# A change to a kernel

A Trainium2 kernel in raw Bass. Each change is traced through the code before it is run; then its result is given, and at the end why.

## The inputs

From the reference program:

~~~python
kernel_name = 'mk_decoder_postln_d1_seqx_r8_62f0ae'
~~~

The reference program's inputs, by name, type and shape:

~~~text
x: float32 [2, 256, 128]
ctx_1024: float32 [2, 512, 128]
L0_attn_w_qkv: float32 [384, 128]
L0_attn_w_out: float32 [128, 128]
L0_attn_q_norm_w: float32 [8]
L0_attn_k_norm_w: float32 [8]
L0_xattn_Wq_c: float32 [128, 128]
L0_xattn_bq_c: float32 [128]
L0_xattn_Wk_s: float32 [128, 128]
L0_xattn_bk_s: float32 [128]
L0_xattn_Wv_s: float32 [128, 128]
L0_xattn_bv_s: float32 [128]
L0_xattn_Wq_s: float32 [128, 128]
L0_xattn_bq_s: float32 [128]
L0_xattn_Wk_c: float32 [128, 128]
L0_xattn_bk_c: float32 [128]
L0_xattn_Wv_c: float32 [128, 128]
L0_xattn_bv_c: float32 [128]
L0_xattn_Wg: float32 [128, 256]
L0_xattn_bg: float32 [128]
L0_ffn_router_scale: float32 [128]
L0_ffn_router_w: float32 [128, 8]
L0_ffn_gating_w: float32 [8, 2, 256, 128]
L0_ffn_linear_w: float32 [8, 256, 128]
L0_ffn_per_expert_scale: float32 [8]
~~~

## The kernel

This version passes the check below. Parts that the changes do not touch are left out, as marked.

~~~python
from contextlib import ExitStack
import concourse.bass as bass
from concourse import mybir
F32 = mybir.dt.float32
BF16 = mybir.dt.bfloat16
U16 = mybir.dt.uint16
U32 = mybir.dt.uint32
ALU = mybir.AluOpType
ACT = mybir.ActivationFunctionType
AX = mybir.AxisListType
P = 128
B, T, C = 2, 256, 128
H, D = 16, 8
L = 512
E, HID = 8, 256
N = B * T
NT = N // P
HT = HID // P
M = B * H
BLOCKS = 3
PIECES = 3
LOWEST = -1e30
Q_PIECE = (0, 1, 2, 0, 1, 0)
K_PIECE = (0, 0, 0, 1, 1, 2)
CF = {"ident": (0, 128), "cos": (128, 384), "sin": (384, 640), "mean8": (640, 768), "pair": (768, 832)}
CB = {"ident": (0, 128), "mask": (128, 256), "sel_expert": (256, 256 + E * P)}
WX = ["Wq_c", "Wk_s", "Wv_s", "Wq_s", "Wk_c", "Wv_c", "Wg_c", "Wg_s"]
SM = {"bq_c": 0, "bk_s": 1, "bv_s": 2, "bq_s": 3, "bk_c": 4, "bv_c": 5, "bg": 6, "q_norm": 7, "k_norm": 8,
      "router_scale": 9, "router_w": 10, "expert_scale": 18}
SMW = 26
def post_norm_decoder(nc, xT, x_tok, ctxT, w_qkv, w_out, w_x, small, gating, linear, const_f, const_b, out):
    ctx = ExitStack()
    def sb(name, shape, dt=F32):
        return ctx.enter_context(nc.sbuf_tensor(name, shape, dt))
    def sem(name):
        return ctx.enter_context(nc.semaphore(name))
    with ctx:
# ... lines 38 to 50 left out
        warm = sb("warm", [P, 512], BF16)
        def constf(name):
            return cf[:, CF[name][0]:CF[name][1]]
        def constb(name, rows=P):
            return cb[0:rows, CB[name][0]:CB[name][1]]
        def wx(name):
            return wx_s[:, WX.index(name), :]
        def smcol(name, n=1):
            return sm_s[:, SM[name]:SM[name] + n]
        ident = constf("ident")
        identb = constb("ident")
        sel_expert = constb("sel_expert", PIECES * E).rearrange("r (e m) -> r e m", e=E)
        cos = constf("cos").rearrange("p (o t) -> p o t", o=1)
        sin = constf("sin").rearrange("p (o t) -> p o t", o=1)
        arena = sb("arena", [P, 7 * 2 * N])
        at = [0]
        def later(n):
            at[0] += n
            assert at[0] <= 7 * 2 * N
            return arena[:, at[0] - n:at[0]]
        def early(i):
            return arena[:, i * 2 * N:(i + 1) * 2 * N].rearrange("p (i n) -> p i n", i=2)
        sq, lnms, rstd, rot_c, rot_s, rot, qkn = (early(i) for i in range(7))
        res = sb("res", [P, 2, N])
        piece = sb("piece", [P, 2, PIECES, N], BF16)
        Q6 = sb("Q6", [P, H, N], BF16)
        K6 = sb("K6", [P, H // 2, N], BF16)
        V9 = sb("V9", [P, NT, H, D + 1])
        nmax = sb("nmax", [P, M, 2])
        probs = sb("probs", [P, 4, BLOCKS * P])
        probsT = sb("probsT", [P, 4, BLOCKS * P])
        rsum = sb("rsum", [P, B, 2, H])
        attn = sb("attn", [P, NT, H, D])
        attnT = sb("attnT", [P, N])
        qscale = sb("qscale", [P, 1])
        pre = sb("pre", [P, 3, NT, C])
        stats = sb("stats", [P, 3, NT, 6])
        mv = sb("mv", [P, 3, NT, 2])
        lnv = sb("lnv", [P, 3, NT])
# ... lines 90 to 98 left out
        QcT = sb("QcT", [P, N])
        KcT = sb("KcT", [P, N])
        Vc = sb("Vc", [P, NT, C])
        nm1 = sb("nm1", [P, NT])
        sum1 = sb("sum1", [P, NT])
        r1 = sb("r1", [P, NT])
        P1 = sb("P1", [P, B, 2, L])
        P1n = sb("P1n", [P, B, 2, L])
        P2 = sb("P2", [P, B, 4, T])
        gd = sb("gd", [P, B, T])
        mixT = sb("mixT", [P, B, T])
        PT1 = later(2048).rearrange("p (b k q) -> p b k q", b=B, k=4)
        nm2 = sb("nm2", [P, 8])
        sum2 = sb("sum2", [P, 8])
        r2 = sb("r2", [P, 8])
        pair_r = sb("pair_r", [P, 8, 64])
        PT2 = later(1024).rearrange("p (b k q) -> p b k q", b=B, k=2)
# ... lines 116 to 134 left out
        lower = sb("lower", [P, E, E])
# ... lines 136 to 146 left out
        psum = ctx.enter_context(nc.psum_tensor("psum", [P, 8, 512], F32))
        banks = [psum[:, i, :] for i in range(8)]
        XBANKS = ((6, 0, 1), (7, 2, 3))
        FBANKS = (4, 5, 0)
        SPREAD, DOWN = 6, (1, 2)
        def bk(b, i):
            return banks[XBANKS[b]["ABC".index(i)]]
        def score_bank(m):
            return banks[m % 4 if m < H else 2 + m % 2]
        def trans_bank(m):
            return banks[4 + m % 2]
        qs = nc.dram_tensor("q_pieces", [H, PIECES, D, N], BF16).ap()
        ks = nc.dram_tensor("k_rows", [H, len(K_PIECE), D, N], BF16).ap()
        names = """in_x in_wqkv in_small in_cf in_cb in_ctx in_wx in_xtok in_wout in_gat in_lin
            zeroed_q zeroed_k zeroed_v consts eps
            proj vproj sq_done ms_done rs_done rot_done qkn_done p0 p1 p2 r1d r2d q_saved k_saved q6_in k6_in vp_done
            ctx_mm ctx_ev s_done max_done exp_done t_mm t_done_v t_done_a pv_done attn_done attnT_mm attnT_done
            wout_done pre_done mv_done rsln_done xn_done x2n_done xt_mm xt_done x2t_mm x2t_done
            qkc_mm qkc_done vc_mm vc_done s1_mm nm1_done exp1_done p1n_done pt1_mm pt1_done
            s2_mm nm2_done exp2_done pair_done pt2_mm pt2_done c2s_mm s2c_mm c2s_done s2c_done gate_mm eg_done gate_read mix_done
            mix_mm rw_done v2_done rr2_done logit_mm logit_done ex_done comb_done combT_mm combT_done bc_mm x2c_done warm_ready
            gates_mm gl_done act_done out_mm y_ready stored chain_v chain_a chain_p""".split()
        S = {n: sem(n) for n in names}
        SCALE = float(D) ** -0.5
        XSCALE = float(C) ** -0.5
        def transposed(m):
            return (S["t_done_a"], m // 4 + 1) if m % 4 == 3 else (S["t_done_v"], m - m // 4 + 1)
        block = ctx.enter_context(nc.Block())
        @block.sync
        def _(sp):
# ... lines 177 to 186 left out
            for odd in range(2):
                src = qs.rearrange("(p o) n d t -> o (n d) p t", o=2)[odd]
                for at, n in q_rows:
                    r0 = 64 * odd + at * D
                    sp.dma_start(Q6[r0:r0 + n * D, odd:H:2, :], src[0:n * D]).then_inc(S["q6_in"], 16)
            sp.wait_ge(S["k6_in"], 2 * 16)
            sp.dma_start(x_s[:, :, :], x_tok).then_inc(S["in_xtok"], 16)
# ... lines 194 to 202 left out
        def _(pool):
            chain = [0]
            def link(ins):
                chain[0] += 1
                ins.then_inc(S["chain_p"], 1)
                pool.wait_ge(S["chain_p"], chain[0])
            nc.gpsimd.memset(eps_rms[:, :], 1e-6)
            nc.gpsimd.memset(eps_ln[:, :], 1e-5).then_inc(S["eps"], 1)
            nc.gpsimd.memset(K6[:, :, :].bitcast(U32), 0).then_inc(S["zeroed_k"], 1)
            nc.gpsimd.memset(V9[:, :, :, :], 1.0).then_inc(S["zeroed_v"], 1)
            link(nc.gpsimd.memset(lower[:, :, :], 0.0))
            nc.gpsimd.affine_select(out=lower[:, :, :], in_=lower[:, :, :], compare_op=ALU.is_ge, fill=1.0, base=0,
                                    pattern=[[-1, E], [1, E]], channel_multiplier=0).then_inc(S["consts"], 1)
            pool.wait_ge(S["p0"], 2)
            nc.gpsimd.tensor_tensor(res[:, 1, :], qkn[:, 1, :], piece[:, 1, 0, :], ALU.subtract).then_inc(S["r2d"], 1)
            pool.wait_ge(S["p1"], 2)
            pool.wait_ge(S["r2d"], 1)
            nc.gpsimd.tensor_tensor(piece[:, 1, 2, :], res[:, 1, :], piece[:, 1, 1, :], ALU.subtract).then_inc(S["r2d"], 1)
        @block.scalar
        def _(act):
            chain = [0]
            def link(ins):
                chain[0] += 1
                ins.then_inc(S["chain_a"], 1)
                act.wait_ge(S["chain_a"], chain[0])
            A = nc.scalar.activation
# ... lines 229 to 235 left out
            for i in range(2):
                act.wait_ge(S["proj"], 1 + 2 * i)
                A(sq[:, i, :], banks[2 * i], ACT.Square).then_inc(S["sq_done"], 1)
            for i in range(2):
                act.wait_ge(S["ms_done"], i + 1)
                link(A(lnms[:, i, :], banks[5 + i], ACT.Ln, bias=eps_rms[:, :]))
                A(rstd[:, i, :], lnms[:, i, :], ACT.Exp, scale=-0.5).then_inc(S["rs_done"], 1)
            act.wait_ge(S["qkn_done"], 1)
            A(piece[:, 0, 0, :], qkn[:, 0, :], ACT.Copy).then_inc(S["p0"], 1)
            act.wait_ge(S["qkn_done"], 2)
            A(piece[:, 1, 0, :], qkn[:, 1, :], ACT.Copy).then_inc(S["p0"], 1)
            def save_k(n):
                for row, p in enumerate(K_PIECE):
                    if p == n:
                        act.dma_start(ks[:, row], piece[:, 1, n, :]).then_inc(S["k_saved"], 16)
# ... lines 251 to 262 left out
            for odd in range(2):
                src = ks.rearrange("(p o) n d t -> o (n d) p t", o=2)[odd]
                act.dma_start(K6[64 * odd:64 * odd + len(K_PIECE) * D, :, :], src).then_inc(S["k6_in"], 16)
            act.wait_ge(S["ctx_mm"], 1)
            A(KsT[:, 0, :], banks[0], ACT.Identity, bias=smcol("bk_s")).then_inc(S["ctx_ev"], 1)
            act.wait_ge(S["ctx_mm"], 2)
            A(KsT[:, 1, :], banks[1], ACT.Identity, bias=smcol("bk_s")).then_inc(S["ctx_ev"], 1)
            act.wait_ge(S["ctx_mm"], 5)
            A(Vs[:, 0:4, :], banks[4].rearrange("p (t c) -> p t c", t=4), ACT.Copy).then_inc(S["ctx_ev"], 1)
            act.wait_ge(S["ctx_mm"], 6)
            A(Vs[:, 4:8, :], banks[5].rearrange("p (t c) -> p t c", t=4), ACT.Copy).then_inc(S["ctx_ev"], 1)
            def exps(m):
                act.wait_ge(S["max_done"], m + 1)
                if m >= 4:
                    act.wait_ge(S["t_mm"], m - 3)
                A(probs[:, m % 4, 0:T], score_bank(m)[:, 0:T], ACT.Exp, bias=nmax[:, m, 1:2])
                A(probs[:, m % 4, T:T + P], score_bank(m)[:, T:T + P], ACT.Exp, bias=nmax[:, m, 0:1]).then_inc(S["exp_done"], 1)
            def trans_out(m):
                act.wait_ge(S["t_mm"], m + 1)
                if m >= 4:
                    act.wait_ge(S["pv_done"], m - 3)
                A(probsT[:, m % 4, :], trans_bank(m)[:, 0:BLOCKS * P], ACT.Copy).then_inc(S["t_done_a"], 1)
            def heads(first, last):
                for m in range(first, last):
                    if m < M:
                        exps(m)
                    if m >= 2 and (m - 2) % 4 == 3:
                        trans_out(m - 2)
            def rs_norm(i, b):
                act.wait_ge(S["mv_done"], 2 * i + b + 1)
                link(A(lnv[:, i, 2 * b:2 * b + 2], mv[:, i, 2 * b:2 * b + 2, 1], ACT.Ln, bias=eps_ln[:, :]))
                A(rs_ln[:, i, 2 * b:2 * b + 2], lnv[:, i, 2 * b:2 * b + 2], ACT.Exp, scale=-0.5).then_inc(S["rsln_done"], 1)
            def v_out(b):
                act.wait_ge(S["vc_mm"], b + 1)
                A(Vc[:, 2 * b:2 * b + 2, :], bk(b, "B")[:, 0:T].rearrange("p (t c) -> p t c", t=2), ACT.Copy).then_inc(S["vc_done"], 1)
            def exp1(b):
                for t in (2 * b, 2 * b + 1):
                    act.wait_ge(S["nm1_done"], t + 1)
                    A(P1[:, b, t % 2, :], bk(b, "CB"[t % 2]), ACT.Exp, bias=nm1[:, t:t + 1], accum_out=sum1[:, t:t + 1]).then_inc(S["exp1_done"], 1)
            def exp2(b, half):
                for s in (2 * half, 2 * half + 1):
                    t = 4 * b + s
                    act.wait_ge(S["nm2_done"], 2 * b + half + 1)
                    A(P2[:, b, s, :], bk(b, "AC"[s // 2])[:, (s % 2) * T:(s % 2 + 1) * T], ACT.Exp, bias=nm2[:, t:t + 1],
                      accum_out=sum2[:, t:t + 1]).then_inc(S["exp2_done"], 1)
            def pt1_out(b):
                for t in (2 * b, 2 * b + 1):
                    act.wait_ge(S["pt1_mm"], t + 1)
                    A(PT1[:, b, :, (t % 2) * P:(t % 2 + 1) * P], bk(b, "BA"[t % 2]).rearrange("p (k q) -> p k q", k=4),
                      ACT.Copy).then_inc(S["pt1_done"], 1)
            def gate_exp(b):
                act.wait_ge(S["gate_mm"], b + 1)
                A(eg[:, b * T:(b + 1) * T], bk(b, "C")[:, 0:T], ACT.Exp, scale=-1.0, bias=nbg[:, :]).then_inc(S["eg_done"], 1)
            def c2s_out(b):
                act.wait_ge(S["c2s_mm"], b + 1)
                A(c2s[:, b * T:(b + 1) * T], bk(b, "B")[:, 0:T], ACT.Identity, bias=smcol("bv_s")).then_inc(S["c2s_done"], 1)
            def rms2(b):
                t2 = slice(2 * b, 2 * b + 2)
                act.wait_ge(S["v2_done"], b + 1)
                link(A(lnms2[:, t2], ms2[:, t2], ACT.Ln, bias=eps_rms[:, :]))
                A(rr2[:, t2], lnms2[:, t2], ACT.Exp, scale=-0.5).then_inc(S["rr2_done"], 1)
            def route(b):
                act.wait_ge(S["logit_done"], b + 1)
                A(ex[:, 2 * b:2 * b + 2, :], shift[:, 2 * b:2 * b + 2, :], ACT.Exp).then_inc(S["ex_done"], 1)
            def gelus(n):
                act.wait_ge(S["gates_mm"], n + 1)
                if n >= 4:
                    act.wait_ge(S["act_done"], n - 3)
                A(gl[:, n % 4, :], banks[FBANKS[n % 3]][:, 0:T], ACT.Gelu_apprx_tanh).then_inc(S["gl_done"], 1)
            heads(0, 21)
            rs_norm(0, 0)
            heads(21, 24)
            v_out(0)
            heads(24, 26)
            exp1(0)
            heads(26, 27)
            exp2(0, 0)
            heads(27, 28)
            exp2(0, 1)
            heads(28, 29)
            pt1_out(0)
            heads(29, M + 2)
            c2s_out(0)
            rs_norm(0, 1)
            gate_exp(0)
            v_out(1)
            rs_norm(1, 0)
            exp1(1)
            rms2(0)
            exp2(1, 0)
# ... lines 353 to 371 left out
        def _(dve):
            chain = [0]
            def link(ins):
                chain[0] += 1
                ins.then_inc(S["chain_v"], 1)
                dve.wait_ge(S["chain_v"], chain[0])
            V = nc.vector
            V.memset(warm[:, :], 0.0).then_inc(S["warm_ready"], 1)
            V.memset(Q6[:, :, :].bitcast(U32), 0).then_inc(S["zeroed_q"], 1)
            dve.wait_ge(S["in_small"], 16)
            V.tensor_scalar(nbg[:, :], smcol("bg"), -1.0, None, ALU.mult)
            link(V.tensor_scalar(qscale[:, :], smcol("q_norm"), SCALE, None, ALU.mult))
            V.tensor_scalar(rw[:, :], smcol("router_w", E), smcol("router_scale"), XSCALE, ALU.mult, ALU.mult).then_inc(S["rw_done"], 1)
            dve.wait_ge(S["in_cf"], 16)
            for i in range(2):
# ... lines 387 to 392 left out
            for i, w in enumerate((qscale[:, :], smcol("k_norm"))):
                dve.wait_ge(S["rs_done"], i + 1)
                dve.wait_ge(S["rot_done"], i + 1)
                V.scalar_tensor_tensor(out=qkn[:, i, :], in0=rot[:, i, :], scalar=w, in1=rstd[:, i, :],
                                       op0=ALU.mult, op1=ALU.mult).then_inc(S["qkn_done"], 1)
            dve.wait_ge(S["p0"], 1)
            dve.wait_ge(S["qkn_done"], 1)
            V.tensor_tensor(res[:, 0, :], qkn[:, 0, :], piece[:, 0, 0, :], ALU.subtract).then_inc(S["r1d"], 1)
            dve.wait_ge(S["vproj"], 1)
            dve.wait_ge(S["zeroed_v"], 1)
            V.tensor_copy(V9[:, :, :, 0:D].rearrange("p t h d -> p (t h) d"),
                          banks[4].rearrange("p (n d) -> p n d", d=D)).then_inc(S["vp_done"], 1)
            dve.wait_ge(S["p1"], 1)
            dve.wait_ge(S["r1d"], 1)
            V.tensor_tensor(piece[:, 0, 2, :], res[:, 0, :], piece[:, 0, 1, :], ALU.subtract).then_inc(S["p2"], 1)
            for b in range(B):
                dve.wait_ge(S["ctx_mm"], 3 + b)
                V.tensor_scalar(QsT[:, b, :], banks[2 + b], smcol("bq_s"), XSCALE, ALU.add, ALU.mult).then_inc(S["ctx_ev"], 1)
            def maxes(m):
                dve.wait_ge(S["s_done"], m + 1)
                V.tensor_reduce(nmax[:, m, 1:2], score_bank(m)[:, 0:T], AX.X, ALU.max, negate=True)
                V.tensor_reduce(nmax[:, m, 0:1], score_bank(m)[:, T:T + P], AX.X, ALU.max, negate=True).then_inc(S["max_done"], 1)
            def trans_out(m):
                dve.wait_ge(S["t_mm"], m + 1)
                if m >= 4:
                    dve.wait_ge(S["pv_done"], m - 3)
                V.tensor_copy(probsT[:, m % 4, :], trans_bank(m)[:, 0:BLOCKS * P]).then_inc(S["t_done_v"], 1)
            def heads(first, last):
                for m in range(first, last):
                    if m < M:
                        maxes(m)
                    if m >= 2 and (m - 2) % 4 != 3:
                        trans_out(m - 2)
            def attn_norm(b):
                dve.wait_ge(S["pv_done"], H * (b + 1))
                acc = banks[6 + b][:, 0:2 * H * (D + 1)].rearrange("p (n d) -> p n d", d=D + 1)
                r = rsum[:, b, :, :].rearrange("p t (h o) -> p (t h) o", o=1)
                link(V.reciprocal(r, acc[:, :, D:D + 1]))
                V.tensor_tensor(attn[:, 2 * b:2 * b + 2, :, :].rearrange("p t h d -> p (t h) d"), acc[:, :, 0:D],
                                r.broadcast_to([P, 2 * H, D]), ALU.mult).then_inc(S["attn_done"], 1)
            def attnT_out(b):
                dve.wait_ge(S["attnT_mm"], b + 1)
                V.tensor_copy(attnT[:, b * T:(b + 1) * T], bk(b, "B")[:, 0:T]).then_inc(S["attnT_done"], 1)
            def norm_in(i, b, psum, other, mm, count):
                t2 = slice(2 * b, 2 * b + 2)
                dve.wait_ge(S[mm], count)
                link(V.tensor_tensor(pre[:, i, t2, :], psum, other[:, t2, :], ALU.add))
                for t in (2 * b, 2 * b + 1):
                    ins = V.bn_stats(stats[:, i, t, :], pre[:, i, t, :])
                link(ins)
                for t in (2 * b, 2 * b + 1):
                    ins = V.bn_aggr(mv[:, i, t, :], stats[:, i, t, :])
                ins.then_inc(S["mv_done"], 1)
            def norm_out(i, b, dst, done):
                dve.wait_ge(S["rsln_done"], 2 * i + b + 1)
                dve.wait_ge(S["mv_done"], 2 * i + b + 1)
                for t in (2 * b, 2 * b + 1):
                    V.tensor_scalar(dst[:, t, :], pre[:, i, t, :], mv[:, i, t, 0:1], rs_ln[:, i, t:t + 1],
                                    ALU.subtract, ALU.mult).then_inc(S[done], 1)
            def v2(b):
                t2 = slice(2 * b, 2 * b + 2)
                dve.wait_ge(S["rsln_done"], 2 + b + 1)
                link(V.tensor_tensor(lnms2b[:, t2], mv[:, 1, t2, 1], rs_ln[:, 1, t2], ALU.mult))
                V.tensor_tensor(ms2[:, t2], lnms2b[:, t2], rs_ln[:, 1, t2], ALU.mult).then_inc(S["v2_done"], 1)
            def xT_out(i, b):
                dst = (x1T, x2T)[i]
                dve.wait_ge(S[("xt_mm", "x2t_mm")[i]], b + 1)
                V.tensor_copy(dst[:, b * T:(b + 1) * T], bk(b, "A")[:, 0:T]).then_inc(S[("xt_done", "x2t_done")[i]], 1)
            def qk_out(b):
                dve.wait_ge(S["qkc_mm"], b + 1)
                c = slice(b * T, (b + 1) * T)
                V.tensor_scalar(QcT[:, c], bk(b, "A")[:, 0:T], smcol("bq_c"), XSCALE, ALU.add, ALU.mult)
                V.tensor_scalar(KcT[:, c], bk(b, "A")[:, T:2 * T], smcol("bk_c"), None, ALU.add).then_inc(S["qkc_done"], 1)
            def max1(b):
                for t in (2 * b, 2 * b + 1):
                    dve.wait_ge(S["s1_mm"], t + 1)
                    V.tensor_reduce(nm1[:, t:t + 1], bk(b, "CB"[t % 2]), AX.X, ALU.max, negate=True).then_inc(S["nm1_done"], 1)
            def max2(b, s):
                dve.wait_ge(S["s2_mm"], 2 * b + s + 1)
                V.tensor_reduce(nm2[:, 4 * b + 2 * s:4 * b + 2 * s + 2], bk(b, "AC"[s]).rearrange("p (h k) -> p h k", h=2),
                                AX.X, ALU.max, negate=True).then_inc(S["nm2_done"], 1)
            def p1_norm(b):
                for t in (2 * b, 2 * b + 1):
                    dve.wait_ge(S["exp1_done"], t + 1)
                    link(V.reciprocal(r1[:, t:t + 1], sum1[:, t:t + 1]))
                    V.tensor_scalar(P1n[:, b, t % 2, :], P1[:, b, t % 2, :], r1[:, t:t + 1], None, ALU.mult).then_inc(S["p1n_done"], 1)
            def pairs(b):
                dve.wait_ge(S["exp2_done"], 4 * (b + 1))
                link(V.reciprocal(r2[:, 4 * b:4 * b + 4], sum2[:, 4 * b:4 * b + 4]))
                for s in range(4):
                    t = 4 * b + s
                    ins = V.tensor_scalar(pair_r[:, t, :], constf("pair"), r2[:, t:t + 1], None, ALU.mult)
                ins.then_inc(S["pair_done"], 1)
            def pt2_out(b):
                dve.wait_ge(S["pt2_mm"], b + 1)
                V.tensor_copy(PT2[:, b, :, :], bk(b, "C").rearrange("p (k q) -> p k q", k=2)).then_inc(S["pt2_done"], 1)
            def s2c_out(b):
                c = slice(b * T, (b + 1) * T)
                dve.wait_ge(S["s2c_mm"], b + 1)
                V.tensor_scalar(s2c[:, c], bk(b, "A")[:, 0:T], smcol("bv_c"), None, ALU.add).then_inc(S["s2c_done"], 1)
                dve.wait_ge(S["s2c_done"], b + 1)
                dve.wait_ge(S["c2s_done"], b + 1)
                link(V.tensor_tensor(diff[:, c], c2s[:, c], s2c[:, c], ALU.subtract))
            def mix(b):
                c = slice(b * T, (b + 1) * T)
                dve.wait_ge(S["eg_done"], b + 1)
                link(V.tensor_scalar(eg1[:, c], eg[:, c], 1.0, None, ALU.add))
                link(V.reciprocal(gate[:, c], eg1[:, c]))
                link(V.tensor_tensor(gd[:, b, :], gate[:, c], diff[:, c], ALU.mult))
                V.tensor_tensor(mixT[:, b, :], gd[:, b, :], s2c[:, c], ALU.add).then_inc(S["mix_done"], 1)
            def logits(b):
                t2 = slice(2 * b, 2 * b + 2)
# ... lines 505 to 527 left out
                def wide(ap):
                    return ap.rearrange("p (t o) -> p t o", o=1).broadcast_to([P, 2, E])
# ... lines 530 to 541 left out
            def combT_out(b):
                dve.wait_ge(S["combT_mm"], b + 1)
                V.tensor_copy(combT[:, b * T:(b + 1) * T], bk(b, "B").bitcast(BF16)[0:PIECES * E, 0:T]).then_inc(S["combT_done"], 1)
            pairview = lambda ap: ap[:, 0:T].rearrange("p (t c) -> p t c", t=2)
            def norm1_in(b):
                dve.wait_ge(S["in_xtok"], 16)
                norm_in(0, b, pairview(bk(b, "A")), x_s, "wout_done", b + 1)
            def norm2_in(b):
                norm_in(1, b, pairview(bk(b, "B")), x1, "mix_mm", b + 1)
            def norm3_in(b):
                norm_in(2, b, pairview(banks[DOWN[b]]), x2, "out_mm", E * HT * (b + 1))
            def scaled(m):
                b, e = m // E, m % E
                dve.wait_ge(S["bc_mm"], m + 1)
                dve.wait_ge(S["x2t_done"], b + 1)
                V.tensor_tensor(x2c[:, b, e, :], x2T[:, b * T:(b + 1) * T], banks[SPREAD][:, 0:T], ALU.mult).then_inc(S["x2c_done"], 1)
            def acts_of(n):
                dve.wait_ge(S["gl_done"], n + 1)
                if n >= 4:
                    dve.wait_ge(S["out_mm"], n - 3)
                V.tensor_tensor(acts[:, n % 4, :], banks[FBANKS[n % 3]][:, T:2 * T], gl[:, n % 4, :], ALU.mult).then_inc(S["act_done"], 1)
            def x1_out(b):
                norm_out(0, b, x1, "xn_done")
            def x2_out(b):
                norm_out(1, b, x2, "x2n_done")
            def y_out(b):
                norm_out(2, b, y_s, "y_ready")
            heads(0, 19)
            attn_norm(0)
            heads(19, 20)
            attnT_out(0)
            heads(20, 21)
            norm1_in(0)
            heads(21, 22)
            x1_out(0)
            heads(22, 23)
            xT_out(0, 0)
# ... lines 579 to 588 left out
            pairs(0)
            heads(28, 29)
            pt2_out(0)
            heads(29, M + 2)
            s2c_out(0)
            attn_norm(1)
            attnT_out(1)
            norm1_in(1)
            mix(0)
            x1_out(1)
            norm2_in(0)
            xT_out(0, 1)
            qk_out(1)
# ... lines 602 to 636 left out
        def _(pe):
            def mm(out, lhsT, rhs, start=True, stop=True, **kw):
                return nc.tensor.matmul(out, lhsT, rhs, start=start, stop=stop, **kw)
            pe.wait_ge(S["warm_ready"], 1)
# ... lines 641 to 644 left out
            for i in range(4):
                mm(banks[i], wqkv_s[:, i, :], xT_s[:, :]).then_inc(S["proj"], 1)
            for t in range(NT):
                ins = mm(banks[4][:, t * P:(t + 1) * P], xT_s[:, t * P:(t + 1) * P], wqkv_s[:, 4, :])
            ins.then_inc(S["vproj"], 1)
            pe.wait_ge(S["in_cf"], 16)
            for i in range(2):
                pe.wait_ge(S["sq_done"], i + 1)
                mm(banks[5 + i], constf("mean8"), sq[:, i, :]).then_inc(S["ms_done"], 1)
            pe.wait_ge(S["in_ctx"], 16)
            pe.wait_ge(S["in_wx"], 16)
            pe.wait_ge(S["rot_done"], 2)
            for j, w in enumerate(("Wk_s", "Wq_s")):
                for b in range(B):
                    mm(banks[2 * j + b], wx(w), ctxT_s[:, b * L:(b + 1) * L]).then_inc(S["ctx_mm"], 1)
            pe.wait_ge(S["vp_done"], 1)
            pe.wait_ge(S["rs_done"], 1)
            for b in range(B):
                for t in range(4):
                    k = 4 * b + t
                    ins = mm(banks[4 + b][:, t * P:(t + 1) * P], ctxT_s[:, k * P:(k + 1) * P], wx("Wv_s"))
                ins.then_inc(S["ctx_mm"], 1)
            mask = constb("mask").rearrange("p (o k) -> p o k", o=1).broadcast_to([P, 2, P])
            pe.wait_ge(S["in_cb"], 16)
            pe.wait_ge(S["q6_in"], 6 * 16)
            pe.wait_ge(S["k6_in"], 2 * 16)
            pe.wait_ge(S["ctx_ev"], 6)
            def scores(m):
                b, h = m // H, m % H
                if m >= H:
                    pe.wait_ge(S["exp_done"], m - 1)
                elif m >= 4:
                    pe.wait_ge(S["exp_done"], m - 3)
                o = score_bank(m)
                q0 = b * T
                mm(o[:, P:3 * P].rearrange("p (n k) -> p n k", n=2), identb, mask, stop=False, skip_group_check=True)
                mm(o[:, 0:T], Q6[:, h, q0 + P:q0 + T], K6[:, h // 2, q0:q0 + T], start=False, stop=False, skip_group_check=True)
                mm(o[:, T:T + P], Q6[:, h, q0:q0 + P], K6[:, h // 2, q0:q0 + P], start=False,
                   skip_group_check=True).then_inc(S["s_done"], 1)
            def transposes(m):
                pe.wait_ge(S["exp_done"], m + 1)
                if m >= 2:
                    pe.wait_ge(*transposed(m - 2))
                for i in range(BLOCKS):
                    ins = nc.tensor.transpose(trans_bank(m)[:, i * P:(i + 1) * P], probs[:, m % 4, i * P:(i + 1) * P], ident)
                ins.then_inc(S["t_mm"], 1)
            def values(m):
                b, h = m // H, m % H
                pe.wait_ge(*transposed(m))
                acc = banks[6 + b][:, 0:2 * H * (D + 1)].rearrange("p (t h d) -> p t h d", t=2, h=H)
                mm(acc[:, 1, h, :], probsT[:, m % 4, 0:P], V9[:, 2 * b, h, :], stop=False)
                mm(acc[:, 1, h, :], probsT[:, m % 4, P:2 * P], V9[:, 2 * b + 1, h, :], start=False)
                mm(acc[:, 0, h, :], probsT[:, m % 4, 2 * P:3 * P], V9[:, 2 * b, h, :]).then_inc(S["pv_done"], 1)
            def heads(first, last):
                for m in range(first, last):
                    if m < M:
                        scores(m)
                    if 2 <= m < M + 2:
                        transposes(m - 2)
                    if m >= 3:
                        values(m - 3)
            def attn_t(b):
                pe.wait_ge(S["attn_done"], b + 1)
                pe.wait_ge(S["exp_done"], H * (b + 1))
                for t in range(2):
                    ins = nc.tensor.transpose(bk(b, "B")[:, t * P:(t + 1) * P],
                                              attn[:, 2 * b + t, :, :].rearrange("p h d -> p (h d)"), ident)
                ins.then_inc(S["attnT_mm"], 1)
            def attn_out(b):
                pe.wait_ge(S["in_wout"], 16)
                pe.wait_ge(S["attnT_done"], b + 1)
                for t in (2 * b, 2 * b + 1):
                    ins = mm(bk(b, "A")[:, (t % 2) * P:(t % 2 + 1) * P], attnT[:, t * P:(t + 1) * P], wout_s[:, :])
                ins.then_inc(S["wout_done"], 1)
            def x_t(i, b):
                src = (x1, x2)[i]
                pe.wait_ge(S[("xn_done", "x2n_done")[i]], 2 * (b + 1))
                for t in (2 * b, 2 * b + 1):
                    ins = nc.tensor.transpose(bk(b, "A")[:, (t % 2) * P:(t % 2 + 1) * P], src[:, t, :], ident)
                ins.then_inc(S[("xt_mm", "x2t_mm")[i]], 1)
            def qk_char(b):
                c = slice(b * T, (b + 1) * T)
                pe.wait_ge(S["xt_done"], b + 1)
                mm(bk(b, "A")[:, 0:T], wx("Wq_c"), x1T[:, c])
                mm(bk(b, "A")[:, T:2 * T], wx("Wk_c"), x1T[:, c]).then_inc(S["qkc_mm"], 1)
            def v_char(b):
                for t in (2 * b, 2 * b + 1):
                    ins = mm(bk(b, "B")[:, (t % 2) * P:(t % 2 + 1) * P], x1T[:, t * P:(t + 1) * P], wx("Wv_c"))
                ins.then_inc(S["vc_mm"], 1)
            def s1(b):
                pe.wait_ge(S["qkc_done"], b + 1)
                for t in (2 * b, 2 * b + 1):
                    if t % 2:
                        pe.wait_ge(S["vc_done"], b + 1)
                    mm(bk(b, "CB"[t % 2]), QcT[:, t * P:(t + 1) * P], KsT[:, b, :]).then_inc(S["s1_mm"], 1)
            def s2(b, half):
                if half:
                    pe.wait_ge(S["exp1_done"], 2 * b + 1)
                for s in (2 * half, 2 * half + 1):
                    ins = mm(bk(b, "AC"[half])[:, (s % 2) * T:(s % 2 + 1) * T], QsT[:, b, s * P:(s + 1) * P], KcT[:, b * T:(b + 1) * T])
                ins.then_inc(S["s2_mm"], 1)
            def pt1(b, q):
                t = 2 * b + q
                pe.wait_ge(S["p1n_done"], t + 1)
                pe.wait_ge(*((S["exp1_done"], 2 * b + 2) if q == 0 else (S["exp2_done"], 4 * b + 2)))
                for k in range(4):
                    ins = nc.tensor.transpose(bk(b, "BA"[q])[:, k * P:(k + 1) * P], P1n[:, b, q, k * P:(k + 1) * P], ident)
                ins.then_inc(S["pt1_mm"], 1)
            def pt2(b):
                pe.wait_ge(S["pair_done"], b + 1)
                for k in range(2):
                    for s in range(4):
                        o = k * T + s * 64
                        ins = mm(bk(b, "C")[:, o:o + 64], P2[:, b, s, k * P:(k + 1) * P], pair_r[:, 4 * b + s, :])
                ins.then_inc(S["pt2_mm"], 1)
            def c2s_mm(b):
                pe.wait_ge(S["pt1_done"], 2 * (b + 1))
                for k in range(4):
                    ins = mm(bk(b, "B")[:, 0:T], Vs[:, 4 * b + k, :], PT1[:, b, k, :], start=(k == 0), stop=(k == 3))
                ins.then_inc(S["c2s_mm"], 1)
            def s2c_mm(b):
                pe.wait_ge(S["pt1_done"], 2 * (b + 1))
                pe.wait_ge(S["pt2_done"], b + 1)
                for k in range(2):
                    ins = mm(bk(b, "A")[:, 0:T], Vc[:, 2 * b + k, :], PT2[:, b, k, :], start=(k == 0), stop=(k == 1))
                ins.then_inc(S["s2c_mm"], 1)
            def gate_mm(b):
                c = slice(b * T, (b + 1) * T)
                pe.wait_ge(S["c2s_done"], b + 1)
                mm(bk(b, "C")[:, 0:T], wx("Wg_c"), c2s[:, c], stop=False)
                pe.wait_ge(S["s2c_done"], b + 1)
                mm(bk(b, "C")[:, 0:T], wx("Wg_s"), s2c[:, c], start=False).then_inc(S["gate_mm"], 1)
            def mix_t(b):
                pe.wait_ge(S["mix_done"], b + 1)
                for t in range(2):
                    ins = nc.tensor.transpose(bk(b, "B")[:, t * P:(t + 1) * P], mixT[:, b, t * P:(t + 1) * P], ident)
                ins.then_inc(S["mix_mm"], 1)
            def logit_mm(b):
                pe.wait_ge(S["rw_done"], 1)
                pe.wait_ge(S["x2t_done"], b + 1)
                for t in (2 * b, 2 * b + 1):
                    ins = mm(bk(b, "C")[:, (t % 2) * E:(t % 2 + 1) * E], x2T[:, t * P:(t + 1) * P], rw[:, :])
                ins.then_inc(S["logit_mm"], 1)
            def comb_t(b):
                pe.wait_ge(S["comb_done"], b + 1)
                for t in (2 * b, 2 * b + 1):
                    ins = nc.tensor.transpose(bk(b, "B").bitcast(BF16)[0:PIECES * E, (t % 2) * P:(t % 2 + 1) * P],
                                              combp[:, t, :, :].rearrange("p n e -> p (n e)"), identb)
                ins.then_inc(S["combT_mm"], 1)
            def spread(m):
                b, e = m // E, m % E
                pe.wait_ge(S["combT_done"], b + 1)
                if m >= 1:
                    pe.wait_ge(S["x2c_done"], m)
                mm(banks[SPREAD][:, 0:T], sel_expert[:, e, :], combT[:, b * T:(b + 1) * T]).then_inc(S["bc_mm"], 1)
            def gates(n):
                b, e, ht = n // (E * HT), n // HT % E, n % HT
                if n == 0:
                    pe.wait_ge(S["t_done_v"], M - M // 4)
                    pe.wait_ge(S["t_done_a"], M // 4)
                    pe.wait_ge(S["in_gat"], 32)
                pe.wait_ge(S["x2t_done"], b + 1)
                if n >= 3:
                    pe.wait_ge(S["act_done"], n - 2)
                mm(banks[FBANKS[n % 3]][:, 0:T], gat_s[:, e, 0, ht, :], x2T[:, b * T:(b + 1) * T])
                pe.wait_ge(S["x2c_done"], b * E + e + 1)
                mm(banks[FBANKS[n % 3]][:, T:2 * T], gat_s[:, e, 1, ht, :], x2c[:, b, e, :]).then_inc(S["gates_mm"], 1)
            def down(n):
                b, e, ht = n // (E * HT), n // HT % E, n % HT
                i = n % (E * HT)
                if n == 0:
                    pe.wait_ge(S["in_lin"], 16)
                pe.wait_ge(S["act_done"], n + 1)
                for t in range(2):
                    ins = mm(banks[DOWN[b]][:, t * P:(t + 1) * P], acts[:, n % 4, t * P:(t + 1) * P], lin_s[:, e, ht, :],
                             start=(i == 0 and t == 0), stop=(i == E * HT - 1), skip_group_check=True)
                ins.then_inc(S["out_mm"], 1)
            heads(0, 19)
            attn_t(0)
            heads(19, 20)
            attn_out(0)
            heads(20, 22)
            x_t(0, 0)
            heads(22, 23)
            qk_char(0)
# ... lines 830 to 841 left out
            heads(28, 29)
            c2s_mm(0)
            heads(29, 30)
            s2c_mm(0)
            heads(30, M + 3)
            gate_mm(0)
            attn_t(1)
            attn_out(1)
            mix_t(0)
            x_t(0, 1)
            qk_char(1)
            v_char(1)
            s1(1)
# ... lines 855 to 884 left out
def _constants():
    import numpy as np
    def bf16_bits(a):
        return (np.ascontiguousarray(a, np.float32).view(np.uint32) >> 16).astype(np.uint16)
    ident = np.eye(P, dtype=np.float32)
    half = D // 2
# ... lines 891 to 893 left out
    cos = np.tile(np.concatenate([c, c]), (H, 1))
    sin = np.tile(np.concatenate([-s, s]), (H, 1))
# ... lines 896 to 900 left out
    mask = np.where(i[:, None] < i[None, :], lowest, np.float32(0))
# ... lines 902 to 906 left out
def kernel(**inputs):
# ... lines 908 to 915 left out
    def cols(m):
        return m.reshape(P, C).T
# ... lines 918 to 920 left out
    small += [np.tile(a["L0_attn_q_norm_w"], H)[:, None], np.tile(a["L0_attn_k_norm_w"], H)[:, None]]
# ... lines 922 to 939 left out
    args = [nc.dram_tensor(k, v.shape, mb.dt.from_np(v.dtype), kind="ExternalInput").ap() for k, v in arrays.items()]
    out = nc.dram_tensor("out", (P, NT, C), mb.dt.float32, kind="ExternalOutput").ap()
# ... lines 942 to 946 left out
~~~

## The check

Each version is built for the chip and then run in the instruction-level simulator with its race detector on. The run must end, and the outputs must be finite and agree with the reference within bounds. A version can fail by a data race, a semaphore race, a deadlock, NaN or inf, wrong values, a read of memory that it has not written, or a refusal by the build. The simulator fills memory that was never written with NaN and refuses most reads of bytes that still belong to an earlier tile. The race detector takes semaphore waits and drains, with what follows from them, as order. Queue order serves between TensorE's matmuls and transposes, except in the row-tile case below; on another engine it does not order a compute instruction's write after an earlier compute instruction's read, whatever the distance. It also counts as data races, when nothing orders them, two engines on one PSUM bank and 32-partition quadrant, reads included; two matmuls from different row tiles of one tiling mode into one bank and quadrant; and two Pool instructions in which different Q7 cores both read or both write the same 16 partitions, the cores being counted from each operand's start partition. A wait on an engine's compute instruction covers its earlier compute instructions. Most reads of SBUF or PSUM bytes last written under another tensor's name are refused, padding included.

## Change 1, to the kernel above

~~~diff
--- before.py
+++ after.py
@@ -57,6 +57,8 @@
             return wx_s[:, WX.index(name), :]
         def smcol(name, n=1):
             return sm_s[:, SM[name]:SM[name] + n]
+        def diagonal(flat, at):
+            return bass.AP(flat.tensor, flat.offset + at, [list(flat.ap[0]), [P + D, H // 2], [1, D]])
         ident = constf("ident")
         identb = constb("ident")
         sel_expert = constb("sel_expert", PIECES * E).rearrange("r (e m) -> r e m", e=E)
@@ -75,12 +77,12 @@
         piece = sb("piece", [P, 2, PIECES, N], BF16)
         Q6 = sb("Q6", [P, H, N], BF16)
         K6 = sb("K6", [P, H // 2, N], BF16)
-        V9 = sb("V9", [P, NT, H, D + 1])
+        VP = sb("VP", [P, NT, H, P])
         nmax = sb("nmax", [P, M, 2])
         probs = sb("probs", [P, 4, BLOCKS * P])
         probsT = sb("probsT", [P, 4, BLOCKS * P])
-        rsum = sb("rsum", [P, B, 2, H])
-        attn = sb("attn", [P, NT, H, D])
+        lnsum = sb("lnsum", [P, B, T])
+        rsum = sb("rsum", [P, B, T])
         attnT = sb("attnT", [P, N])
         qscale = sb("qscale", [P, 1])
         pre = sb("pre", [P, 3, NT, C])
@@ -102,11 +104,11 @@
         nm1 = sb("nm1", [P, NT])
         sum1 = sb("sum1", [P, NT])
         r1 = sb("r1", [P, NT])
-        P1 = sb("P1", [P, B, 2, L])
-        P1n = sb("P1n", [P, B, 2, L])
-        P2 = sb("P2", [P, B, 4, T])
-        gd = sb("gd", [P, B, T])
-        mixT = sb("mixT", [P, B, T])
+        after = VP[:, :, :, :].rearrange("p (b t) h c -> p b (t h c)", b=B)
+        P1 = after[:, :, 0:2 * L].rearrange("p b (t k) -> p b t k", t=2)
+        P2 = after[:, :, 2 * L:4 * L].rearrange("p b (t k) -> p b t k", t=4)
+        gd = after[:, :, 4 * L:4 * L + T]
+        mixT = after[:, :, 4 * L + T:4 * L + 2 * T]
         PT1 = later(2048).rearrange("p (b k q) -> p b k q", b=B, k=4)
         nm2 = sb("nm2", [P, 8])
         sum2 = sb("sum2", [P, 8])
@@ -160,7 +162,7 @@
         names = """in_x in_wqkv in_small in_cf in_cb in_ctx in_wx in_xtok in_wout in_gat in_lin
             zeroed_q zeroed_k zeroed_v consts eps
             proj vproj sq_done ms_done rs_done rot_done qkn_done p0 p1 p2 r1d r2d q_saved k_saved q6_in k6_in vp_done
-            ctx_mm ctx_ev s_done max_done exp_done t_mm t_done_v t_done_a pv_done attn_done attnT_mm attnT_done
+            ctx_mm ctx_ev s_done max_done exp_done t_mm t_done_v t_done_a pv_done rsum_done attn_done
             wout_done pre_done mv_done rsln_done xn_done x2n_done xt_mm xt_done x2t_mm x2t_done
             qkc_mm qkc_done vc_mm vc_done s1_mm nm1_done exp1_done p1n_done pt1_mm pt1_done
             s2_mm nm2_done exp2_done pair_done pt2_mm pt2_done c2s_mm s2c_mm c2s_done s2c_done gate_mm eg_done gate_read mix_done
@@ -209,7 +211,14 @@
             nc.gpsimd.memset(eps_rms[:, :], 1e-6)
             nc.gpsimd.memset(eps_ln[:, :], 1e-5).then_inc(S["eps"], 1)
             nc.gpsimd.memset(K6[:, :, :].bitcast(U32), 0).then_inc(S["zeroed_k"], 1)
-            nc.gpsimd.memset(V9[:, :, :, :], 1.0).then_inc(S["zeroed_v"], 1)
+            nc.gpsimd.memset(VP[:, 0:2, :, :], 0.0)
+            nc.gpsimd.memset(VP[:, 2:4, :, :], 0.0).then_inc(S["chain_p"], 1)
+            pool.wait_ge(S["chain_p"], 1)
+            for half in range(2):
+                for t in range(NT):
+                    ones = VP[:, t, half * (H // 2):(half + 1) * (H // 2), :].rearrange("p h c -> p (h c)")
+                    last = nc.gpsimd.memset(diagonal(ones, 64 * (1 - half)), 1.0)
+            last.then_inc(S["zeroed_v"], 1)
             link(nc.gpsimd.memset(lower[:, :, :], 0.0))
             nc.gpsimd.affine_select(out=lower[:, :, :], in_=lower[:, :, :], compare_op=ALU.is_ge, fill=1.0, base=0,
                                     pattern=[[-1, E], [1, E]], channel_multiplier=0).then_inc(S["consts"], 1)
@@ -275,8 +284,8 @@
                 act.wait_ge(S["max_done"], m + 1)
                 if m >= 4:
                     act.wait_ge(S["t_mm"], m - 3)
-                A(probs[:, m % 4, 0:T], score_bank(m)[:, 0:T], ACT.Exp, bias=nmax[:, m, 1:2])
-                A(probs[:, m % 4, T:T + P], score_bank(m)[:, T:T + P], ACT.Exp, bias=nmax[:, m, 0:1]).then_inc(S["exp_done"], 1)
+                A(probs[:, m % 4, 0:P], score_bank(m)[:, 0:P], ACT.Exp, bias=nmax[:, m, 0:1])
+                A(probs[:, m % 4, P:3 * P], score_bank(m)[:, P:3 * P], ACT.Exp, bias=nmax[:, m, 1:2]).then_inc(S["exp_done"], 1)
             def trans_out(m):
                 act.wait_ge(S["t_mm"], m + 1)
                 if m >= 4:
@@ -288,6 +297,11 @@
                         exps(m)
                     if m >= 2 and (m - 2) % 4 == 3:
                         trans_out(m - 2)
+            def sums(b):
+                act.wait_ge(S["pv_done"], H * (b + 1))
+                A(lnsum[0:64, b, :], banks[6 + b][64:128, 0:T], ACT.Ln)
+                link(A(lnsum[64:128, b, :], banks[6 + b][0:64, T:2 * T], ACT.Ln))
+                A(rsum[:, b, :], lnsum[:, b, :], ACT.Exp, scale=-1.0).then_inc(S["rsum_done"], 1)
             def rs_norm(i, b):
                 act.wait_ge(S["mv_done"], 2 * i + b + 1)
                 link(A(lnv[:, i, 2 * b:2 * b + 2], mv[:, i, 2 * b:2 * b + 2, 1], ACT.Ln, bias=eps_ln[:, :]))
@@ -297,6 +311,8 @@
                 A(Vc[:, 2 * b:2 * b + 2, :], bk(b, "B")[:, 0:T].rearrange("p (t c) -> p t c", t=2), ACT.Copy).then_inc(S["vc_done"], 1)
             def exp1(b):
                 for t in (2 * b, 2 * b + 1):
+                    if t == 2:
+                        act.wait_ge(S["pv_done"], M)
                     act.wait_ge(S["nm1_done"], t + 1)
                     A(P1[:, b, t % 2, :], bk(b, "CB"[t % 2]), ACT.Exp, bias=nm1[:, t:t + 1], accum_out=sum1[:, t:t + 1]).then_inc(S["exp1_done"], 1)
             def exp2(b, half):
@@ -329,7 +345,9 @@
                 if n >= 4:
                     act.wait_ge(S["act_done"], n - 3)
                 A(gl[:, n % 4, :], banks[FBANKS[n % 3]][:, 0:T], ACT.Gelu_apprx_tanh).then_inc(S["gl_done"], 1)
-            heads(0, 21)
+            heads(0, 19)
+            sums(0)
+            heads(19, 21)
             rs_norm(0, 0)
             heads(21, 24)
             v_out(0)
@@ -343,6 +361,7 @@
             pt1_out(0)
             heads(29, M + 2)
             c2s_out(0)
+            sums(1)
             rs_norm(0, 1)
             gate_exp(0)
             v_out(1)
@@ -400,8 +419,12 @@
             V.tensor_tensor(res[:, 0, :], qkn[:, 0, :], piece[:, 0, 0, :], ALU.subtract).then_inc(S["r1d"], 1)
             dve.wait_ge(S["vproj"], 1)
             dve.wait_ge(S["zeroed_v"], 1)
-            V.tensor_copy(V9[:, :, :, 0:D].rearrange("p t h d -> p (t h) d"),
-                          banks[4].rearrange("p (n d) -> p n d", d=D)).then_inc(S["vp_done"], 1)
+            for half in range(2):
+                for t in range(NT):
+                    own = VP[:, t, half * (H // 2):(half + 1) * (H // 2), :].rearrange("p h c -> p (h c)")
+                    src = banks[4][:, t * P + half * 64:t * P + half * 64 + 64].rearrange("p (h d) -> p h d", d=D)
+                    ins = V.tensor_copy(diagonal(own, 64 * half), src)
+            ins.then_inc(S["vp_done"], 1)
             dve.wait_ge(S["p1"], 1)
             dve.wait_ge(S["r1d"], 1)
             V.tensor_tensor(piece[:, 0, 2, :], res[:, 0, :], piece[:, 0, 1, :], ALU.subtract).then_inc(S["p2"], 1)
@@ -410,8 +433,8 @@
                 V.tensor_scalar(QsT[:, b, :], banks[2 + b], smcol("bq_s"), XSCALE, ALU.add, ALU.mult).then_inc(S["ctx_ev"], 1)
             def maxes(m):
                 dve.wait_ge(S["s_done"], m + 1)
-                V.tensor_reduce(nmax[:, m, 1:2], score_bank(m)[:, 0:T], AX.X, ALU.max, negate=True)
-                V.tensor_reduce(nmax[:, m, 0:1], score_bank(m)[:, T:T + P], AX.X, ALU.max, negate=True).then_inc(S["max_done"], 1)
+                V.tensor_reduce(nmax[:, m, 0:1], score_bank(m)[:, 0:P], AX.X, ALU.max, negate=True)
+                V.tensor_reduce(nmax[:, m, 1:2], score_bank(m)[:, P:3 * P], AX.X, ALU.max, negate=True).then_inc(S["max_done"], 1)
             def trans_out(m):
                 dve.wait_ge(S["t_mm"], m + 1)
                 if m >= 4:
@@ -424,15 +447,10 @@
                     if m >= 2 and (m - 2) % 4 != 3:
                         trans_out(m - 2)
             def attn_norm(b):
-                dve.wait_ge(S["pv_done"], H * (b + 1))
-                acc = banks[6 + b][:, 0:2 * H * (D + 1)].rearrange("p (n d) -> p n d", d=D + 1)
-                r = rsum[:, b, :, :].rearrange("p t (h o) -> p (t h) o", o=1)
-                link(V.reciprocal(r, acc[:, :, D:D + 1]))
-                V.tensor_tensor(attn[:, 2 * b:2 * b + 2, :, :].rearrange("p t h d -> p (t h) d"), acc[:, :, 0:D],
-                                r.broadcast_to([P, 2 * H, D]), ALU.mult).then_inc(S["attn_done"], 1)
-            def attnT_out(b):
-                dve.wait_ge(S["attnT_mm"], b + 1)
-                V.tensor_copy(attnT[:, b * T:(b + 1) * T], bk(b, "B")[:, 0:T]).then_inc(S["attnT_done"], 1)
+                dve.wait_ge(S["rsum_done"], b + 1)
+                c = slice(b * T, (b + 1) * T)
+                V.tensor_tensor(attnT[0:64, c], banks[6 + b][0:64, 0:T], rsum[0:64, b, :], ALU.mult)
+                V.tensor_tensor(attnT[64:128, c], banks[6 + b][64:128, T:2 * T], rsum[64:128, b, :], ALU.mult).then_inc(S["attn_done"], 1)
             def norm_in(i, b, psum, other, mm, count):
                 t2 = slice(2 * b, 2 * b + 2)
                 dve.wait_ge(S[mm], count)
@@ -475,7 +493,7 @@
                 for t in (2 * b, 2 * b + 1):
                     dve.wait_ge(S["exp1_done"], t + 1)
                     link(V.reciprocal(r1[:, t:t + 1], sum1[:, t:t + 1]))
-                    V.tensor_scalar(P1n[:, b, t % 2, :], P1[:, b, t % 2, :], r1[:, t:t + 1], None, ALU.mult).then_inc(S["p1n_done"], 1)
+                    V.tensor_scalar(P1[:, b, t % 2, :], P1[:, b, t % 2, :], r1[:, t:t + 1], None, ALU.mult).then_inc(S["p1n_done"], 1)
             def pairs(b):
                 dve.wait_ge(S["exp2_done"], 4 * (b + 1))
                 link(V.reciprocal(r2[:, 4 * b:4 * b + 4], sum2[:, 4 * b:4 * b + 4]))
@@ -569,7 +587,6 @@
             heads(0, 19)
             attn_norm(0)
             heads(19, 20)
-            attnT_out(0)
             heads(20, 21)
             norm1_in(0)
             heads(21, 22)
@@ -592,7 +609,6 @@
             heads(29, M + 2)
             s2c_out(0)
             attn_norm(1)
-            attnT_out(1)
             norm1_in(1)
             mix(0)
             x1_out(1)
@@ -677,9 +693,10 @@
                     pe.wait_ge(S["exp_done"], m - 3)
                 o = score_bank(m)
                 q0 = b * T
-                mm(o[:, P:3 * P].rearrange("p (n k) -> p n k", n=2), identb, mask, stop=False, skip_group_check=True)
-                mm(o[:, 0:T], Q6[:, h, q0 + P:q0 + T], K6[:, h // 2, q0:q0 + T], start=False, stop=False, skip_group_check=True)
-                mm(o[:, T:T + P], Q6[:, h, q0:q0 + P], K6[:, h // 2, q0:q0 + P], start=False,
+                diag = o[:, 0:4 * P].rearrange("p (n k) -> p n k", n=2)[:, :, 0:P]
+                mm(diag, identb, mask, stop=False, skip_group_check=True)
+                mm(o[:, P:3 * P], Q6[:, h, q0 + P:q0 + T], K6[:, h // 2, q0:q0 + T], start=False, stop=False, skip_group_check=True)
+                mm(o[:, 0:P], Q6[:, h, q0:q0 + P], K6[:, h // 2, q0:q0 + P], start=False,
                    skip_group_check=True).then_inc(S["s_done"], 1)
             def transposes(m):
                 pe.wait_ge(S["exp_done"], m + 1)
@@ -691,10 +708,10 @@
             def values(m):
                 b, h = m // H, m % H
                 pe.wait_ge(*transposed(m))
-                acc = banks[6 + b][:, 0:2 * H * (D + 1)].rearrange("p (t h d) -> p t h d", t=2, h=H)
-                mm(acc[:, 1, h, :], probsT[:, m % 4, 0:P], V9[:, 2 * b, h, :], stop=False)
-                mm(acc[:, 1, h, :], probsT[:, m % 4, P:2 * P], V9[:, 2 * b + 1, h, :], start=False)
-                mm(acc[:, 0, h, :], probsT[:, m % 4, 2 * P:3 * P], V9[:, 2 * b, h, :]).then_inc(S["pv_done"], 1)
+                acc = banks[6 + b][:, (h // 8) * T:(h // 8 + 1) * T]
+                mm(acc, VP[:, 2 * b, h, :], probsT[:, m % 4, 0:T], start=(h % 8 == 0), stop=False, skip_group_check=True)
+                mm(acc[:, P:T], VP[:, 2 * b + 1, h, :], probsT[:, m % 4, T:T + P], start=False, stop=(h % 8 == 7),
+                   skip_group_check=True).then_inc(S["pv_done"], 1)
             def heads(first, last):
                 for m in range(first, last):
                     if m < M:
@@ -703,16 +720,9 @@
                         transposes(m - 2)
                     if m >= 3:
                         values(m - 3)
-            def attn_t(b):
-                pe.wait_ge(S["attn_done"], b + 1)
-                pe.wait_ge(S["exp_done"], H * (b + 1))
-                for t in range(2):
-                    ins = nc.tensor.transpose(bk(b, "B")[:, t * P:(t + 1) * P],
-                                              attn[:, 2 * b + t, :, :].rearrange("p h d -> p (h d)"), ident)
-                ins.then_inc(S["attnT_mm"], 1)
             def attn_out(b):
                 pe.wait_ge(S["in_wout"], 16)
-                pe.wait_ge(S["attnT_done"], b + 1)
+                pe.wait_ge(S["attn_done"], b + 1)
                 for t in (2 * b, 2 * b + 1):
                     ins = mm(bk(b, "A")[:, (t % 2) * P:(t % 2 + 1) * P], attnT[:, t * P:(t + 1) * P], wout_s[:, :])
                 ins.then_inc(S["wout_done"], 1)
@@ -748,7 +758,7 @@
                 pe.wait_ge(S["p1n_done"], t + 1)
                 pe.wait_ge(*((S["exp1_done"], 2 * b + 2) if q == 0 else (S["exp2_done"], 4 * b + 2)))
                 for k in range(4):
-                    ins = nc.tensor.transpose(bk(b, "BA"[q])[:, k * P:(k + 1) * P], P1n[:, b, q, k * P:(k + 1) * P], ident)
+                    ins = nc.tensor.transpose(bk(b, "BA"[q])[:, k * P:(k + 1) * P], P1[:, b, q, k * P:(k + 1) * P], ident)
                 ins.then_inc(S["pt1_mm"], 1)
             def pt2(b):
                 pe.wait_ge(S["pair_done"], b + 1)
@@ -820,7 +830,6 @@
                              start=(i == 0 and t == 0), stop=(i == E * HT - 1), skip_group_check=True)
                 ins.then_inc(S["out_mm"], 1)
             heads(0, 19)
-            attn_t(0)
             heads(19, 20)
             attn_out(0)
             heads(20, 22)
@@ -845,7 +854,6 @@
             s2c_mm(0)
             heads(30, M + 3)
             gate_mm(0)
-            attn_t(1)
             attn_out(1)
             mix_t(0)
             x_t(0, 1)
~~~

### Trace

1. Hunks in order.
- `diagonal`: a hand-built AP, partition dim kept, then `[P + D, H // 2]`, `[1, D]`.
- Buffers: `V9` becomes `VP` [128,4,16,128]. `rsum` becomes [P,2,256], `lnsum` is added and `attn` removed.
- `P1`, `P2`, `gd`, `mixT` become views of `VP` (`after`). `P1n` is removed.
- Names: `attnT_mm`, `attnT_done` go and `rsum_done` comes.
- Pool: two zero memsets of `VP` with a raw `chain_p` increment and wait, then eight diagonal memsets of 1.0.
- ACT: `exps` column layout, `sums`, an extra wait in `exp1`, and placement of `sums(0)`, `sums(1)`.
- DVE: diagonal copies of V, `maxes` layout, a new `attn_norm`, in-place `P1`, and removal of `attnT_out`.
- PE: `scores` layout, `values` transposed into banks 6/7, `attn_t` removed, `attn_out` waits on `attn_done`, `pt1` reads `P1`.

2. `diagonal` and its bounds. `flat` is eight heads by 128, 1024 elements per partition. Element (h,d) sits at `at + 136h + d`, which is row h, column 8h + d + at. The largest is 64 + 7*136 + 7 = 1023, inside the slice. For half 0 the values go to columns 0..63 and the ones to 64..127; half 1 swaps these. Partitions come from dim 0 only, as the Trainium skill (SBUF page) requires. Legal.

3. Space. Removed bytes per partition: V9 2304, P1 8192, P1n 8192, P2 8192, gd 2048, mixT 2048, old rsum 256, attn 2048, total 33280. Added: VP 32768, lnsum 2048, rsum 2048, total 36864. Growth is 3584 bytes; the full total cannot be formed because several allocations are left out.

4. Views of `VP`. Each batch has 2*16*128 = 4096 elements: P1 0..1023, P2 1024..2047, gd 2048..2303, mixT 2304..2559. They do not overlap and carry the name VP. Can P1 for batch 0 be written while `values` still reads? ACT has passed `act.wait_ge(S["pv_done"], H * (b + 1))` with 16 in `sums(0)`, and heads 0..15 read only t = 0,1. For batch 1, `if t == 2: act.wait_ge(S["pv_done"], M)` covers it. DVE reaches gd and mixT after `rsum_done`, which follows those waits. Closed.

5. Pool, where the new memsets stand. The counter starts as `chain = [0]`. The new code is `nc.gpsimd.memset(VP[:, 2:4, :, :], 0.0).then_inc(S["chain_p"], 1)` and `pool.wait_ge(S["chain_p"], 1)`. This orders both zero memsets before the ones, since a wait on the second covers the first. The Python `chain[0]` stays 0, however.

6. Does that matter to the following `link`? The next use is `link(nc.gpsimd.memset(lower[:, :, :], 0.0))`. It sets `chain[0]` to 1, attaches an increment that will take the semaphore from 1 to 2, and emits `pool.wait_ge(S["chain_p"], 1)`. The semaphore is already 1 from the VP memset, so this wait passes at once, whether or not the `lower` memset has finished. Before the change the same wait needed the `lower` memset's own increment (0 to 1).

7. The next instruction is `nc.gpsimd.affine_select(out=lower[:, :, :], in_=lower[:, :, :], ...)`, reading and rewriting the very bytes the memset writes. Is there any other order? Between the two stands only the wait on 1. Earlier waits concern VP. The later `pool.wait_ge(S["p0"], 2)` comes after the select. The check takes semaphore waits and drains as order, and the excuse for queue order is named for TensorE only. The Trainium skill's GPSIMD page says completion gates what waits on the semaphore and does not hold back the next Pool instruction; its stale-read measurement concerns different cores, while here each core handles the same partitions in both instructions, so on the chip the harm may not show. The detector's rule still leaves a write followed by an adjacent read and write of `lower` without order.

8. Is it a semaphore race too? The second increment comes after the first wait has passed on the same queue, and the second wait is satisfied by the first increment alone on every schedule. It is a stale wait, not one that competing increments may decide. The fault is on the data.

9. ACT `sums`. The first Ln reads bank 6 partitions 64..127, columns 0..255 (sums of heads 0..7), into lnsum 0..63; the second does the mirror. Only the second is linked, and a wait on it covers the first. The Exp then reads bytes already written. `attn_norm` multiplies bank rows 0..63, columns 0..255 and rows 64..127, columns 256..511 by them. Heads and features line up.

10. Scores and values. `diag` covers columns 0..127 and 256..383: query block 0 on key block 0, and query block 1 on key block 1. The mask's `start` clears the bank's bits, so columns 128..255 are overwritten by the score matmul and the others accumulate. After transposing, probsT columns 0..255 pair key block 0 with both query blocks, and 256..383 pair key block 1 with query block 1, as `values` uses them. In the accumulator, h = 0 starts columns 0..255 and h = 8 starts columns 256..511; the second start clears bits only, after the first group has ended. Values agree.

11. Banks after `attn_t` goes. Bank 6 is written by `attn_out(0)` after `attn_done` 1, hence after the ACT and DVE reads. Bank 0 is written by `v_char(0)`, past scores waits that need far more than 16 of `exp_done`. Bank 2 in batch 1 follows `transposes(31)` with `exp_done` 32. No conflict arises.

12. Progress. `sums(0)` stands after ACT `heads(0, 19)` and needs `values(15)`, issued at PE m = 18. That needs ACT `trans_out(15)` at m = 17 and DVE copies through m = 18, all earlier than the new waits. `sums(1)` needs PE `heads(30, M + 3)`, which precedes `gate_mm(0)`. No cycle appears.

13. Diagonal V copies: eight copies from bank 4, the last incrementing `vp_done`, after `zeroed_v`; they and the ones touch disjoint columns. The in-place `P1` write is guarded by `exp1_done` and read by PE after `p1n_done`. Both close.

14. Weighing. The arithmetic and bank ordering hold. The stale `chain_p` wait is met early, on every schedule, and leaves the `lower` memset and `affine_select` unordered. The forecast is a data race on `lower`.

Verdict before the run: it fails with a data race (chance of passing: 7 in 100).

### Result

The version failed with a data race.

~~~text
RaceCondition: Single-core race (core 0)
READ(lower) without proper synchronization with prior op WRITE(lower) which is Pool instruction #18, but this READ is only synchronized with Pool instructions through #9.
Prior Instruction I-97 :  PL Memset out=[dt.float32@lower_set:[[64, 128], [1, 64]]] mode=Const constant=0  update:S[chain_p]++1
Current Instruction I-99 :  PL TensorScalarAffineSelect out=[dt.float32@lower_set:[[64, 128], [1, 64]]] in=[R[Pool_val_1065353216_100], dt.float32@lower_set:[[64, 128], [1, 64]]] base=0 pattern=[[-1, 8], [1, 8]] channel_multiplier=0 compare_op=AluOpType.is_ge fill_value=nan  update:S[consts]++1
~~~

## Trying a fix

Steps 5 to 7 found this fault. Pool instruction #18 is the `lower` memset, and the order known at the `affine_select` read reaches only #9, the second `VP` memset, eight ones memsets earlier. The raw increment must be counted by `link`.

~~~diff
--- before.py
+++ after.py
@@ -213,6 +213,5 @@
             nc.gpsimd.memset(K6[:, :, :].bitcast(U32), 0).then_inc(S["zeroed_k"], 1)
             nc.gpsimd.memset(VP[:, 0:2, :, :], 0.0)
-            nc.gpsimd.memset(VP[:, 2:4, :, :], 0.0).then_inc(S["chain_p"], 1)
-            pool.wait_ge(S["chain_p"], 1)
+            link(nc.gpsimd.memset(VP[:, 2:4, :, :], 0.0))
             for half in range(2):
                 for t in range(NT):
~~~

`link` now raises `chain[0]` to 1 for the `VP` memset, so the `lower` memset waits for 2, which only its own increment can reach. The wait on 1 still puts both `VP` zero memsets before the ones. No space or new semaphore is added. The remaining risk is a fault later in the kernel that this one hid, perhaps in the reuse of `VP` or in left-out lines; the printed waits appear to close those orders. Chance of passing: 88 in 100.

The patched version passed the check.

The run confirms that the patched version passes the check; it was not run on a chip. The patch cures the fault: the wait for 1 stays before the ones memsets, and the wait after the `lower` memset rises to 2. "must be counted by `link`" is too narrow: raising `chain[0]` by hand or a separate semaphore would also serve. No other printed place needs mending.

## Why change 1 failed

The deciding rule is the check's: on Pool, semaphore waits and drains count as order. In the original kernel the `lower` memset was the first user of `chain_p`, so its wait for 1 needed its own increment. The chip's harm is unclear: each core rereads its own partitions, while the Trainium skill's measured stale read (GPSIMD page) concerns a different core's.

The trace in hindsight. The forecast was right. Steps 5 to 7 decided it, and the patched version's pass agrees with them. Step 8's finding that it is not a semaphore race agrees with what was reported: a data race.

Step 12 is false in "DVE copies through m = 18"; its ACT part is true. `values(15)` waits for ACT's copy of 15, and `transposes(16)` before it waits for copy 14, which DVE makes at m = 16. Its finding of no cycle stands.

Step 11 says "far more than 16"; the `v_char(0)` call is left out, and the last printed scores wait before that gap is 21. The space figures of step 3 recount correctly.

To carry over. When a raw increment is added to a semaphore that a helper also counts in Python, recompute every later wait value of that helper: an uncounted increment lets the next wait pass before its own producer finishes.
